# Splitting of the first expert's four w1 tiles moved earlier and shared among the scalar, vector and GpSimd engines

A Trainium2 kernel in raw Bass, reviewed for correctness before it was run.

## The reference

~~~python
import numpy as np
import jax
import jax.numpy as jnp
def _softmax(x, axis=-1):
    return jax.nn.softmax(x, axis=axis)
def _gelu(x):
    return jax.nn.gelu(x, approximate=True)
def _silu(x):
    return jax.nn.silu(x)
def _sigmoid(x):
    return jax.nn.sigmoid(x)
def _layernorm(x, axis=-1, eps=1e-05):
    m = jnp.mean(x, axis=axis, keepdims=True)
    v = jnp.var(x, axis=axis, keepdims=True)
    return (x - m) / jnp.sqrt(v + eps)
def _scatter_add(tgt, idx, src, axis=0):
    return tgt.at[idx].add(src)
def _segment_sum(src, seg, n):
    return jax.ops.segment_sum(src, seg, n)
kernel_name = 'mk_perceiver_d1_seqx_r2_97bf9a'
def setup_inputs(seed: int=0):
    np.random.seed(seed)
    _w = jnp.asarray
    def _rec_inputs():
        import jax
        import jax.numpy as jnp
        _rk = jax.random.key(seed)
        x = -0.0002928 + 1 * jax.random.normal(jax.random.fold_in(_rk, 1), (4, 128, 512), jnp.float32)
        _lenS = 128 - jax.random.randint(jax.random.fold_in(_rk, 7), (4,), 0, max(1, 128 // 4) + 1, jnp.int32)
        _lenS2 = 2048 - jax.random.randint(jax.random.fold_in(_rk, 8), (4,), 0, max(1, 2048 // 4) + 1, jnp.int32)
        _ctx_1024P = jax.random.normal(jax.random.fold_in(_rk, 11), (4, 16, 512), jnp.float32)
        _ctx_1024c = jax.random.dirichlet(jax.random.fold_in(_rk, 511), 0.3 * jnp.ones((16,), jnp.float32), (4, 2048))
        _ctx_1024t = jnp.einsum('bsk,bkd->bsd', _ctx_1024c, _ctx_1024P)
        _ctx_1024t = _ctx_1024t * jax.lax.rsqrt(jnp.mean(jnp.square(_ctx_1024t)) + 1e-12) * 0.953939
        ctx_1024 = -1.39393e-06 + 0.999914 * (_ctx_1024t + 0.3 * jax.random.normal(jax.random.fold_in(_rk, 611), (4, 2048, 512), jnp.float32))
        fside_BxS2_0 = 0.0132156 + 1.00766 * jax.random.normal(jax.random.fold_in(_rk, 12), (4, 2048), jnp.float32)
        _validS = jnp.arange(128)[None, :] < _lenS[:, None]
        _validS2 = jnp.arange(2048)[None, :] < _lenS2[:, None]
        _causal = jnp.tril(jnp.ones((128, 128), dtype=bool))
        mask_BxS2_bk0 = jnp.logical_not(jnp.broadcast_to(_validS2[:, :], (4, 2048)))
        return (x, ctx_1024, fside_BxS2_0, mask_BxS2_bk0)
    x, ctx_1024, fside_BxS2_0, mask_BxS2_bk0 = _rec_inputs()
    def _L0_xattn_setup():
        import jax, jax.numpy as jnp
        import numpy as np
        EMBED_DIM = 512
        NUM_HEADS = 16
        HEAD_DIM = EMBED_DIM // NUM_HEADS
        B, SQ, SK = (2, 1024, 1024)
        key = jax.random.key(seed)
        ks = jax.random.split(key, 10)
        s = 1.0 / np.sqrt(EMBED_DIM)
        return {'tgt': jax.random.normal(ks[0], (B, SQ, EMBED_DIM), jnp.float32), 'mem': jax.random.normal(ks[1], (B, SK, EMBED_DIM), jnp.float32), 'attn_bias': jax.random.normal(ks[2], (B, SK), jnp.float32), 'memory_key_padding_mask': jax.random.randint(ks[3], (B, SK), 0, 2).astype(bool), 'Wq_w': jax.random.normal(ks[4], (EMBED_DIM, EMBED_DIM), jnp.float32) * s, 'Wq_b': jnp.zeros((EMBED_DIM,), jnp.float32), 'Wkv_w': jax.random.normal(ks[5], (2 * EMBED_DIM, EMBED_DIM), jnp.float32) * s, 'Wkv_b': jnp.zeros((2 * EMBED_DIM,), jnp.float32), 'out_w': jax.random.normal(ks[6], (EMBED_DIM, EMBED_DIM), jnp.float32) * s, 'out_b': jnp.zeros((EMBED_DIM,), jnp.float32)}
    _L0_xattn_all = _L0_xattn_setup()
    _L0_xattn_in = {k: v for k, v in _L0_xattn_all.items() if k in ('Wq_w', 'Wq_b', 'Wkv_w', 'Wkv_b', 'out_w', 'out_b')}
    del _L0_xattn_all
    def _L0_attn_setup():
        import jax, jax.numpy as jnp
        import numpy as np
        B, T, D, H = (2, 1024, 512, 16)
        DH = D // H
        EPS = 1e-07
        HI = 1.0 - 1e-07
        def _clamp(x):
            return jnp.clip(x, EPS, HI)
        def _clamp_nan(x):
            return jnp.nan_to_num(jnp.clip(x, EPS, HI), nan=0.0)
        key = jax.random.key(seed)
        ks = jax.random.split(key, 9)
        s = 0.02
        return {'hidden_states': jax.random.normal(ks[0], (B, T, D), jnp.float32), 'Wq': jax.random.normal(ks[1], (D, D), jnp.float32) * s, 'bq': jax.random.normal(ks[2], (D,), jnp.float32) * s, 'Wk': jax.random.normal(ks[3], (D, D), jnp.float32) * s, 'bk': jax.random.normal(ks[4], (D,), jnp.float32) * s, 'Wv': jax.random.normal(ks[5], (D, D), jnp.float32) * s, 'bv': jax.random.normal(ks[6], (D,), jnp.float32) * s, 'Wo': jax.random.normal(ks[7], (D, D), jnp.float32) * s, 'bo': jax.random.normal(ks[8], (D,), jnp.float32) * s}
    _L0_attn_all = _L0_attn_setup()
    _L0_attn_in = {k: v for k, v in _L0_attn_all.items() if k in ('Wq', 'bq', 'Wk', 'bk', 'Wv', 'bv', 'Wo', 'bo')}
    del _L0_attn_all
    def _L0_ffn_setup():
        import jax, jax.numpy as jnp
        import numpy as np
        N, T, D = (4, 2048, 512)
        NUM_EXPERTS = 8
        EXPERT_CAP = 2.0
        MLP_RATIO = 4
        HIDDEN = MLP_RATIO * D
        key = jax.random.key(seed)
        k1, k2, k3, k4 = jax.random.split(key, 4)
        x = jax.random.normal(k1, (N, T, D), dtype=jnp.float32)
        gate_w = jax.random.truncated_normal(k2, -2.0, 2.0, (D, NUM_EXPERTS), dtype=jnp.float32) * 0.02
        w1 = jax.random.normal(k3, (NUM_EXPERTS, D, HIDDEN), dtype=jnp.float32) * 0.02
        w2 = jax.random.normal(k4, (NUM_EXPERTS, HIDDEN, D), dtype=jnp.float32) * 0.02
        return {'x': x, 'gate_w': gate_w, 'w1': w1, 'w2': w2}
    _L0_ffn_all = _L0_ffn_setup()
    _L0_ffn_in = {k: v for k, v in _L0_ffn_all.items() if k in ('gate_w', 'w1', 'w2')}
    del _L0_ffn_all
    return {'x': x, 'ctx_1024': ctx_1024, 'fside_BxS2_0': fside_BxS2_0, 'mask_BxS2_bk0': mask_BxS2_bk0, 'L0_xattn_Wq_w': _L0_xattn_in['Wq_w'], 'L0_xattn_Wq_b': _L0_xattn_in['Wq_b'], 'L0_xattn_Wkv_w': _L0_xattn_in['Wkv_w'], 'L0_xattn_Wkv_b': _L0_xattn_in['Wkv_b'], 'L0_xattn_out_w': _L0_xattn_in['out_w'], 'L0_xattn_out_b': _L0_xattn_in['out_b'], 'L0_attn_Wq': _L0_attn_in['Wq'], 'L0_attn_bq': _L0_attn_in['bq'], 'L0_attn_Wk': _L0_attn_in['Wk'], 'L0_attn_bk': _L0_attn_in['bk'], 'L0_attn_Wv': _L0_attn_in['Wv'], 'L0_attn_bv': _L0_attn_in['bv'], 'L0_attn_Wo': _L0_attn_in['Wo'], 'L0_attn_bo': _L0_attn_in['bo'], 'L0_ffn_gate_w': _L0_ffn_in['gate_w'], 'L0_ffn_w1': _L0_ffn_in['w1'], 'L0_ffn_w2': _L0_ffn_in['w2']}
def reference(x, ctx_1024, fside_BxS2_0, mask_BxS2_bk0, L0_xattn_Wq_w, L0_xattn_Wq_b, L0_xattn_Wkv_w, L0_xattn_Wkv_b, L0_xattn_out_w, L0_xattn_out_b, L0_attn_Wq, L0_attn_bq, L0_attn_Wk, L0_attn_bk, L0_attn_Wv, L0_attn_bv, L0_attn_Wo, L0_attn_bo, L0_ffn_gate_w, L0_ffn_w1, L0_ffn_w2):
    import jax
    import jax.numpy as jnp
    def _L0_xattn_ref(tgt, mem, attn_bias, memory_key_padding_mask, Wq_w, Wq_b, Wkv_w, Wkv_b, out_w, out_b):
        import jax, jax.numpy as jnp
        import numpy as np
        EMBED_DIM = 512
        NUM_HEADS = 16
        HEAD_DIM = EMBED_DIM // NUM_HEADS
        B, SQ, SK = (2, 1024, 1024)
        b, sq, _ = tgt.shape
        sk = mem.shape[1]
        q = (tgt @ Wq_w.T + Wq_b).reshape(b, sq, NUM_HEADS, HEAD_DIM)
        kv = (mem @ Wkv_w.T + Wkv_b).reshape(b, sk, 2, NUM_HEADS, HEAD_DIM)
        k, v = (kv[:, :, 0], kv[:, :, 1])
        scale = 1.0 / np.sqrt(HEAD_DIM)
        scores = jnp.einsum('bthd,bshd->bhts', q, k * scale)
        scores = scores + attn_bias[:, None, None, :]
        pad = jnp.where(memory_key_padding_mask, 0.0, -jnp.inf).astype(scores.dtype)
        scores = scores + pad[:, None, None, :]
        attn = jax.nn.softmax(scores, axis=-1)
        ctx = jnp.einsum('bhts,bshd->bthd', attn, v)
        out = ctx.reshape(b, sq, EMBED_DIM) @ out_w.T + out_b
        return out
    def _L0_attn_ref(hidden_states, Wq, bq, Wk, bk, Wv, bv, Wo, bo):
        import jax, jax.numpy as jnp
        import numpy as np
        B, T, D, H = (2, 1024, 512, 16)
        DH = D // H
        EPS = 1e-07
        HI = 1.0 - 1e-07
        def _clamp(x):
            return jnp.clip(x, EPS, HI)
        def _clamp_nan(x):
            return jnp.nan_to_num(jnp.clip(x, EPS, HI), nan=0.0)
        b, t, d = hidden_states.shape
        scaling = DH ** (-0.5)
        def heads(x):
            return x.reshape(b, t, H, DH).transpose(0, 2, 1, 3)
        q = _clamp_nan(heads((hidden_states @ Wq.T + bq) * scaling))
        k = _clamp_nan(heads(hidden_states @ Wk.T + bk))
        v = _clamp_nan(heads(hidden_states @ Wv.T + bv))
        attn_weights = _clamp(jnp.einsum('bhtd,bhsd->bhts', q, k))
        attn_probs = _clamp(jax.nn.softmax(attn_weights, axis=-1))
        attn_out = _clamp(jnp.einsum('bhts,bhsd->bhtd', attn_probs, v))
        attn_out = attn_out.transpose(0, 2, 1, 3).reshape(b, t, d)
        return _clamp_nan(attn_out @ Wo.T + bo)
    def _L0_ffn_ref(x, gate_w, w1, w2):
        import jax, jax.numpy as jnp
        import numpy as np
        N, T, D = (4, 2048, 512)
        NUM_EXPERTS = 8
        EXPERT_CAP = 2.0
        MLP_RATIO = 4
        HIDDEN = MLP_RATIO * D
        x = x.astype(jnp.float32)
        n, t, d = x.shape
        k = int(EXPERT_CAP * t / NUM_EXPERTS)
        scores = jnp.einsum('ntd,de->nte', x, gate_w)
        probs = jax.nn.softmax(scores, axis=-1)
        probs = jnp.transpose(probs, (0, 2, 1))
        g, m = jax.lax.top_k(probs, k)
        xin = jax.vmap(lambda xb, mb: xb[mb])(x, m)
        h = jax.nn.gelu(jnp.einsum('nekd,edf->nekf', xin, w1))
        h = jnp.einsum('nekf,efd->nekd', h, w2)
        weighted = g[..., None] * h
        flat_idx = (m + jnp.arange(n, dtype=m.dtype)[:, None, None] * t).reshape(-1)
        out = jnp.zeros((n * t, d), dtype=jnp.float32).at[flat_idx].add(weighted.reshape(-1, d))
        out = out.reshape(n, t, d)
        return out.astype(jnp.bfloat16)
    x = x + _L0_xattn_ref(_layernorm(x, axis=-1), ctx_1024, fside_BxS2_0, mask_BxS2_bk0, L0_xattn_Wq_w, L0_xattn_Wq_b, L0_xattn_Wkv_w, L0_xattn_Wkv_b, L0_xattn_out_w, L0_xattn_out_b)
    x = x + _L0_attn_ref(_layernorm(x, axis=-1), L0_attn_Wq, L0_attn_bq, L0_attn_Wk, L0_attn_bk, L0_attn_Wv, L0_attn_bv, L0_attn_Wo, L0_attn_bo)
    x = x + _L0_ffn_ref(_layernorm(x, axis=-1), L0_ffn_gate_w, L0_ffn_w1, L0_ffn_w2)
    return x
_drawn_inputs = setup_inputs
def setup_inputs(seed=0):
    import zlib
    import numpy as np
    out = dict(_drawn_inputs(seed))
    spreads = {'L0_xattn_Wq_b': (0.0, 0.392), 'L0_xattn_Wkv_b': (0.0, 0.1), 'L0_xattn_out_b': (0.0, 0.1)}
    factors = {'L0_attn_Wq': 8.0,
     'L0_attn_bq': 8.0,
     'L0_attn_Wk': 8.0,
     'L0_attn_bk': 8.0,
     'L0_attn_bv': 8.0,
     'L0_attn_bo': 5.032}
    for name, (base, spread) in spreads.items():
        noise = np.random.default_rng([zlib.crc32(name.encode()), seed]).standard_normal(out[name].shape)
        drawn = base * np.exp(spread * noise) if base else spread * noise
        out[name] = jnp.asarray(drawn.astype(out[name].dtype))
    for name, factor in factors.items():
        out[name] = (out[name] * factor).astype(out[name].dtype)
    return out
~~~

## The kernel before

This version passed the check below.

Parts that the change does not touch are left out, as marked.

~~~python
from contextlib import ExitStack
import concourse.bass as bass
from concourse import mybir
ALU = mybir.AluOpType
ACT = mybir.ActivationFunctionType
AX = mybir.AxisListType
F32 = mybir.dt.float32
F32R = mybir.dt.float32r
BF16 = mybir.dt.bfloat16
I32 = mybir.dt.int32
U8 = mybir.dt.uint8
P = 128
B, T, D = 4, 128, 512
SK = 2048
H, DH = 16, 32
KC = D // P
NCH = SK // P
NJ = B * NCH
STRIPS = P // DH
E, F = 8, 2048
CAP = 2 * T // E
FC = F // P
NQ = F // D
SLOTS = 4
HV = DH + 1
MASKED = 1.0e30
EPS_LN = 1e-5
LO, HI = 1e-7, 1.0 - 1e-7
SCALE = DH ** -0.5
def decoder_layer(nc, x, ctx_t, key_bias, key_mask, wq, bq, wk, bk, wv, bv, wo, bo,
                  sq, sbq, sk, sbk, sv, sbv, so, sbo, gate, w1, w2, out):
    with ExitStack() as ctx:
        def sb(name, shape, dt=F32):
            return ctx.enter_context(nc.sbuf_tensor(name, shape, dt))
        def sem(name):
            return ctx.enter_context(nc.semaphore(name))
        att_w = sb("att_w", [P, 8, KC, D])
        wq_s, wk_s, wv_s, wo_s, sq_s, sk_s, sv_s, so_s = (att_w[:, i] for i in range(8))
        q_wide = att_w[:, 6:8].rearrange("p i c (g t) -> p i c g t", g=KC)
        w_hi = sb("w_hi", [P, SLOTS, KC, D], F32R)
        w_lo = sb("w_lo", [P, SLOTS, KC, D], F32R)
        x_s = sb("x_s", [P, B, D])
        norm = sb("norm", [P, B, D])
# ... lines 44 to 71 left out
        def early(name, shape, dt=F32):
            return attention.enter_context(nc.sbuf_tensor(name, shape, dt))
# ... lines 74 to 80 left out
        v_s = values.enter_context(nc.sbuf_tensor("v_s", [P, B, H, HV], F32))
# ... lines 82 to 87 left out
        def first(name, shape, dt=F32):
            return start.enter_context(nc.sbuf_tensor(name, shape, dt))
# ... lines 90 to 120 left out
        ps = ctx.enter_context(nc.psum_tensor("ps", [P, 4, 512], F32))
        pk = ctx.enter_context(nc.psum_tensor("pk", [P, 512], F32))
        pv = ctx.enter_context(nc.psum_tensor("pv", [P, 512], F32))
        po = ctx.enter_context(nc.psum_tensor("po", [P, 2, 512], F32))
        banks = [ps[:, 0], ps[:, 1], ps[:, 2], ps[:, 3], pk[:], pv[:], po[:, 0], po[:, 1]]
        logits = po[:, 1, 8 * HV:8 * HV + B * E]
        rows3 = nc.dram_tensor("rows3", [NJ, 3, P], BF16, kind="Internal").ap()
# ... lines 128 to 142 left out
        normed = [sem(f"normed{i}") for i in range(5)]
        tr_mm = [sem(f"tr_mm{i}") for i in range(5)]
        tr_hi_ok = [sem(f"tr_hi_ok{i}") for i in range(5)]
        tr_lo_ok = [sem(f"tr_lo_ok{i}") for i in range(4)]
        q_mm = sem("q_mm"); q_out = sem("q_out")
        o_mm = sem("o_mm"); o_out = sem("o_out")
        q2_mm = sem("q2_mm"); k2_mm = sem("k2_mm"); v2_mm = sem("v2_mm")
        wide_ok = sem("wide_ok"); norm_hi_ok = sem("norm_hi_ok"); norm_lo_ok = sem("norm_lo_ok"); cleared = sem("cleared")
        q2_act = sem("q2_act"); q2_out = sem("q2_out"); k2_out = sem("k2_out"); v2_out = sem("v2_out")
        s2_mm = sem("s2_mm"); s2_clamped = sem("s2_clamped"); e2_ok = sem("e2_ok"); pv2_mm = sem("pv2_mm"); pv2_out = sem("pv2_out")
        o2_mm = sem("o2_mm"); o2_out = sem("o2_out")
        g_mm = sem("g_mm"); g_sub = sem("g_sub"); g_exp = sem("g_exp"); g_ok = sem("g_ok"); pt_g = sem("pt_g")
        slot_ok = sem("slot_ok"); slot_mm = sem("slot_mm"); onehot_ok = sem("onehot_ok"); weighted_ok = sem("weighted_ok")
        xin_mm = sem("xin_mm"); xin_dve = sem("xin_dve"); xin_act = sem("xin_act")
        back_mm = sem("back_mm"); back_ok = sem("back_ok")
        raw_in = [sem(f"raw_in{i}") for i in range(2 * NQ)]
        hi_ok = sem("hi_ok"); lo_ok = sem("lo_ok")
        tile_mm = sem("tile_mm")
        x_now_ok = sem("x_now_ok"); xin_hi_ok = sem("xin_hi_ok"); xin_staged = sem("xin_staged"); back_staged = sem("back_staged")
        gelu_ok = sem("gelu_ok"); ht_mm = sem("ht_mm"); ht_hi_ok = sem("ht_hi_ok"); ht_lo_ok = sem("ht_lo_ok")
        y_ok = sem("y_ok"); y_hi_ok = sem("y_hi_ok"); y_lo_ok = sem("y_lo_ok"); sc_mm = sem("sc_mm")
        rounded_ok = sem("rounded_ok"); res_ok = sem("res_ok"); stored = sem("stored")
        SPLITS = ((wq_s, 0, in_wq), (wo_s, 2, in_wo), (sq_s, 3, in_sq), (sv_s, 1, in_sv), (sk_s, 0, in_sk), (so_s, 3, in_so))
        TURN_BANKS = [[0, 1, 2, 3], [4, 5, 6, 7], [4, 5, 6, 7], [4] * 4, [4] * 4]
        V2_BANKS = [0, 1, 2, 4]
        SPLIT_AT = (0, 1, 4)
        def turned(i, b):
            return banks[TURN_BANKS[i][b]].rearrange("p (k t) -> p k t", k=KC)
        def of_batch(tensor, b):
            return tensor[:, :, b * T:(b + 1) * T]
        def chunk_j(eng, t):
            return eng.value_load(table[0:1, bass.ds(t, 1)], min_val=0, max_val=NJ - 1)
        def chunk_b(eng, t):
            return eng.value_load(table[0:1, bass.ds(t + (NJ + 1), 1)], min_val=0, max_val=B - 1)
        def last_chunk(eng):
            eng.wait_ge(table_ok, 2)
            return eng.value_load(table[0:1, 2 * (NJ + 1):2 * (NJ + 1) + 1], min_val=B - 1, max_val=NJ - 1)
        def w_tile(e, i):
            if i < NQ:
                w = w1[bass.ds(e, 1), :, i * D:(i + 1) * D]
            else:
                w = w2[bass.ds(e, 1), (i - NQ) * D:(i - NQ + 1) * D, :]
            return w.rearrange("a (k p) n -> p (a k) n", p=P)
        def prime(eng, *sems):
            for s in sems:
                eng.sem_inc(s, 1)
        block = ctx.enter_context(nc.Block())
        @block.sync
        def _(sp):
            sp.dma_start(mask_s[:], key_mask).then_inc(in_mask, 16)
            sp.dma_start(kb_s[:], key_bias).then_inc(in_mask, 16)
# ... lines 194 to 202 left out
            def load_bias(t):
                j = chunk_j(sp, t)
                sp.wait_ge(s_mm, t + 1)
                sp.dma_start(bias3[0:3, :], rows3[bass.ds(j, 1)].rearrange("a r n -> (a r) n")).then_inc(bias_in, 16)
            sp.wait_ge(rows_ok, 1)
            sp.dma_start(rows3, kb_3[:]).then_inc(rows_out, 16)
            last = last_chunk(sp)
            load_chunk(0)
            sp.dma_start(wv_s, wv.rearrange("(k p) n -> p k n", p=P)).then_inc(in_wv, 16)
            sp.wait_ge(rows_out, 16)
            sp.wait_ge(consts, 6)
            with sp.Fori(0, last) as t:
                load_bias(t)
                sp.wait_ge(v_mm, t + 2)
                load_chunk(t + 1)
            load_bias(last)
            sp.wait_ge(v_out, last + 1)
            sp.dma_start(bv_b[:], sbv.partition_broadcast(P)).then_inc(in_sb, 16)
            sp.dma_start(bo_b[:], sbo.partition_broadcast(P)).then_inc(in_sb, 16)
            sp.wait_ge(v_mm, last + 2)
            sp.wait_ge(att_lo_ok, 5)
            for i in range(2 * NQ):
                if i == 6:
                    sp.wait_ge(s2_mm, 2 * B)
                sp.dma_start(att_w[:, i], w_tile(0, i)).then_inc(raw_in[i], 16)
            with sp.Fori(1, E) as e:
                for i in range(2 * NQ):
                    sp.wait_ge(lo_ok, e * 8 + (i - 7))
                    sp.dma_start(att_w[:, i], w_tile(e, i)).then_inc(raw_in[i], 16)
            for b in range(B):
                sp.wait_ge(res_ok, b + 1)
                sp.dma_start(out[b], x_s[:, b]).then_inc(stored, 16)
            sp.wait_ge(stored, 16 * B)
        @block.gpsimd
        def _(pool):
            g = nc.gpsimd
            def inverse_roots(n):
                for b in range(B):
                    pool.wait_ge(var_ok, n * B + b + 1)
                    g.tensor_tensor(rstd[:, b:b + 1], rstd[:, b:b + 1], minus_half[:, b:b + 1], ALU.pow).then_inc(rstd_ok, 1)
            g.memset(ident[:], 0.0).then_inc(pchain, 1)
            g.memset(minus_half[:], -0.5).then_inc(pchain, 1)
            g.memset(tri[:], 1.0).then_inc(pchain, 1)
            g.memset(ones3[:], 0.0).then_inc(pchain, 1)
            g.iota(idx[:, 0:1], pattern=[[0, 1]], base=0, channel_multiplier=1,
                   allow_small_or_imprecise_dtypes=True).then_inc(consts, 1)
            g.iota(slots[:], pattern=[[1, NJ + 1]], base=0, channel_multiplier=0,
                   allow_small_or_imprecise_dtypes=True).then_inc(consts, 1)
            g.iota(iota_s[:], pattern=[[1, CAP]], base=1, channel_multiplier=0,
                   allow_small_or_imprecise_dtypes=True).then_inc(consts, 1)
            pool.wait_ge(pchain, 4)
            g.affine_select(out=ident[:], in_=ident[:], compare_op=ALU.not_equal, fill=1.0, base=0,
                            pattern=[[-1, P]], channel_multiplier=1).then_inc(consts, 1)
            g.affine_select(out=tri[:], in_=tri[:], compare_op=ALU.is_gt, fill=0.0, base=0,
                            pattern=[[1, NJ]], channel_multiplier=-1).then_inc(consts, 1)
            g.memset(bias3[:], 0.0).then_inc(consts, 1)
            g.memset(ones3[0:3, :], 1.0).then_inc(consts, 1)
            g.memset(idx[:, 5:6], 1.0).then_inc(consts, 1)
            g.memset(v_s[:, :, :, DH:HV], 1.0).then_inc(consts, 1)
            g.memset(state[:], 0.0).then_inc(consts, 1)
            g.memset(run_max[:], -MASKED).then_inc(consts, 1)
            inverse_roots(0)
            last = last_chunk(pool)
            pool.wait_ge(q_out, 4)
            with pool.Fori(0, last + 1) as t:
                b = chunk_b(pool, t)
                pool.wait_ge(s_mm, t + 1)
                g.tensor_copy(q_now[:], qt[:, bass.ds(b, 1)].rearrange("p a k n -> p (a k) n")).then_inc(q_staged, 1)
            inverse_roots(1)
            for i in range(2):
                pool.wait_ge(att_lo_ok, 5 + i)
                g.memset(att_w[:, 6 + i], 0.0).then_inc(cleared, 1)
            inverse_roots(2)
            pool.wait_ge(o2_mm, B)
            for b in range(B):
                pool.wait_ge(norm_hi_ok, b + 1)
                if b:
                    pool.wait_ge(norm_lo_ok, b)
                g.tensor_tensor(norm_lo[:, b], norm[:, b], norm_hi[:, b], ALU.subtract).then_inc(norm_lo_ok, 1)
            pool.wait_ge(norm_lo_ok, B)
            def stage_input(e):
                pool.wait_ge(tile_mm, e * 8 - 4)
                now = xin[:, :, bass.ds(e, 1)].rearrange("p k a n -> p (k a) n")
                g.tensor_copy(x_now[:], now).then_inc(x_now_ok, 1)
                g.tensor_copy(xin_hi[:], now).then_inc(x_now_ok, 1)
                pool.wait_ge(x_now_ok, e * 2)
                g.tensor_tensor(xin_lo[:], x_now[:], xin_hi[:], ALU.subtract).then_inc(xin_staged, 1)
            def stage_back(e):
                g.tensor_copy(back_now[:], back[:, bass.ds(e, 1), :].rearrange("p a n -> p (a n)")).then_inc(back_staged, 1)
            pool.wait_ge(back_ok, 4)
            stage_back(0)
            with pool.Fori(1, E) as e:
                stage_input(e)
                pool.wait_ge(sc_mm, e)
                stage_back(e)
        @block.scalar
        def _(act):
            a = nc.scalar
            prime(act, pt_act)
            def split_att(n):
                w, slot, landed = SPLITS[n]
                act.wait_ge(landed, 16)
                a.copy(w_hi[:, slot], w).then_inc(att_hi_ok, 1)
            def transposed(i, b):
                act.wait_ge(tr_mm[i], b + 1)
                a.copy(of_batch(tr_hi, b), turned(i, b)).then_inc(tr_hi_ok[i], 1)
            def k_evacuate(t):
                act.wait_ge(k_mm, t + 1)
# ... lines 311 to 313 left out
            def softmax_chunk(t, more):
# ... lines 315 to 324 left out
                act.wait_ge(pt_mm, 4 * t + 4)
                a.copy(big_b[:, 3 * KC:4 * KC].rearrange("p h k -> p (h k)"), ps[:, 3]).then_inc(pt_act, 1)
            last = last_chunk(act)
            split_att(0)
            act.dma_start(wo_s, wo.rearrange("(k p) n -> p k n", p=P)).then_inc(in_wo, 16)
            act.dma_start(bo_b[:], bo.partition_broadcast(P)).then_inc(in_bo, 16)
            for w, s, landed in ((sq, sq_s, in_sq), (sv, sv_s, in_sv), (sk, sk_s, in_sk), (so, so_s, in_so)):
                act.dma_start(s, w.rearrange("(k p) n -> p k n", p=P)).then_inc(landed, 16)
            act.dma_start(gate_s[:], gate.rearrange("(k p) e -> p k e", p=P)).then_inc(in_gate, 16)
            for b in range(B):
                transposed(0, b)
            split_att(1)
            act.wait_ge(in_cols, 80)
            k_evacuate(0)
            split_att(2)
            split_att(3)
            act.wait_ge(q_mm, KC)
            split_att(4)
            with act.Fori(0, last) as t:
                softmax_chunk(t, True)
            softmax_chunk(last, False)
            for i in (1, 2):
                for b in range(B):
                    transposed(i, b)
            for c in range(KC):
                act.wait_ge(q2_mm, c + 1)
                a.activation(qt[:, :, c], banks[4 + c].rearrange("p (b t) -> p b t", b=B), ACT.Identity,
                             bias=cols[:, 2, c:c + 1]).then_inc(q2_act, 1)
            split_att(5)
            def widen(b):
                act.wait_ge(q2_out, KC)
                act.wait_ge(cleared, min(b, 1) + 1)
                if b >= 2:
                    act.wait_ge(s2_mm, 2 * b - 2)
                for c in range(STRIPS):
                    r = slice(c * DH, (c + 1) * DH)
                    a.copy(q_wide[r, b % 2, c], qt[r, b]).then_inc(wide_ok, 1)
            for c in range(KC):
                act.wait_ge(k2_mm, c + 1)
                a.activation(kt2[:, :, c], ps[:, c].rearrange("p (b t) -> p b t", b=B), ACT.Identity,
                             bias=cols[:, 3, c:c + 1]).then_inc(q2_act, 1)
                if c in (0, 2):
                    widen(c // 2)
            def split_first(i, used):
                act.wait_ge(raw_in[i], 16)
                act.wait_ge(used, KC)
                a.copy(w_hi[:, i], att_w[:, i]).then_inc(hi_ok, 1)
            def exps2(u):
                half = big_a if u % 2 == 0 else big_b
                act.wait_ge(s2_clamped, u + 1)
                if u >= 2:
                    act.wait_ge(pv2_mm, u - 1)
                a.activation(half[:, 8:16], half[:, 0:8], ACT.Exp).then_inc(e2_ok, 1)
            def gate_transposed(b):
                act.wait_ge(tr_mm[4], b + 1)
                a.copy(tr_gate[:, b], turned(4, b)).then_inc(tr_hi_ok[4], 1)
            exps2(0)
            exps2(1)
            widen(2)
            for u in range(2 * B):
                if u + 2 < 2 * B:
                    exps2(u + 2)
                if u == 1:
                    widen(3)
                if u == 2:
                    transposed(3, 0)
                if u == 3:
                    transposed(3, 1)
                if u == 5:
                    gate_transposed(0)
                    transposed(3, 2)
                if u == 6:
                    gate_transposed(1)
                if u in SPLIT_AT:
                    i = SPLIT_AT.index(u)
                    split_first(i, (k2_mm, v2_mm, o_mm)[i])
            transposed(3, B - 1)
            split_first(3, o2_mm)
            gate_transposed(2)
            for b in range(B):
                if b == B - 1:
                    gate_transposed(3)
                act.wait_ge(normed[4], b + 1)
                a.copy(norm_hi[:, b], norm[:, b]).then_inc(norm_hi_ok, 1)
            act.wait_ge(g_sub, 1)
            a.activation(gsm[:, 2], gsm[:, 1], ACT.Exp).then_inc(g_exp, 1)
            for i in range(4):
                c = 2 * i + 1
                act.wait_ge(xin_mm, c + 1)
                a.copy(xin[:, c % 4].rearrange("p e (b s) -> p b e s", b=B)[:, 2 * (c // 4):2 * (c // 4) + 2],
                       banks[c].rearrange("p (b e s) -> p b e s", b=2, e=E)).then_inc(xin_act, 1)
            act.wait_ge(xin_dve, 4)
            act.wait_ge(xin_act, 4)
            a.copy(xin_hi[:], xin[:, :, 0]).then_inc(xin_hi_ok, 1)
            def split_hi(e, i):
                act.wait_ge(raw_in[i], e * 16 + 16)
                act.wait_ge(tile_mm, e * 8 + (i - SLOTS + 1))
                a.copy(w_hi[:, i % SLOTS], att_w[:, i]).then_inc(hi_ok, 1)
            def gelu(e, q):
                act.wait_ge(tile_mm, e * 8 + (q + 1))
                if q >= 2 or not isinstance(e, int):
                    act.wait_ge(ht_mm, e * 4 + (q - 1))
                a.activation(h_s[:, q % 2], (pk, pv)[q % 2][:], ACT.Gelu_apprx_tanh).then_inc(gelu_ok, 1)
            def transposed_hi(e, q):
                act.wait_ge(ht_mm, e * 4 + (q + 1))
                a.copy(ht_hi[:, q * 4:q * 4 + 4].rearrange("p c n -> p (c n)"), po[:, 1]).then_inc(ht_hi_ok, 1)
            def expert(e, more):
                gelu(e, 0)
# ... lines 433 to 443 left out
                if more:
                    for i in range(SLOTS):
                        split_hi(e + 1, i)
                act.wait_ge(y_ok, e + 1)
                if not isinstance(e, int) or e > 0:
                    act.wait_ge(sc_mm, e)
                a.copy(y_hi[:], y_s[:]).then_inc(y_hi_ok, 1)
            expert(0, True)
            with act.Fori(1, E - 1) as e:
# ... lines 453 to 455 left out
        def _(dve):
# ... lines 457 to 467 left out
            def normed_batch(i, b):
                ln_count[0] += 1
                dve.wait_ge(rstd_ok, ln_count[0])
                v.tensor_scalar(norm[:, b], x_s[:, b], aggr[:, b, 0:1], rstd[:, b:b + 1],
                                ALU.subtract, ALU.mult).then_inc(normed[i], 1)
            def transposed(i, b):
                dve.wait_ge(tr_hi_ok[i], b + 1)
                v.tensor_tensor(of_batch(tr_lo, b), turned(i, b), of_batch(tr_hi, b), ALU.subtract).then_inc(tr_lo_ok[i], 1)
            def split_att(n):
                w, slot, _ = SPLITS[n]
                dve.wait_ge(att_hi_ok, n + 1)
                v.tensor_tensor(w_lo[:, slot], w, w_hi[:, slot], ALU.subtract).then_inc(att_lo_ok, 1)
            def heads(ap):
                return ap.rearrange("p (g j d) -> p j g d", j=STRIPS, d=DH)
# ... lines 482 to 490 left out
            v.tensor_tensor(idx[:, 7:8], idx[:, 3:4], idx[:, 6:7], ALU.max).then_inc(act_ok, 1)
            link(v.tensor_scalar(kb_m[:], mask_s[:], 1.0, MASKED, ALU.subtract, ALU.mult))
            link(v.tensor_tensor(kb_m[:], kb_m[:], kb_s[:], ALU.add))
            link(v.tensor_copy(kb_3[:, 0], kb_m[:]))
            link(v.tensor_tensor(kb_m[:], kb_m[:], kb_3[:, 0], ALU.subtract))
            link(v.tensor_copy(kb_3[:, 1], kb_m[:]))
            link(v.tensor_tensor(kb_m[:], kb_m[:], kb_3[:, 1], ALU.subtract))
            v.tensor_copy(kb_3[:, 2], kb_m[:]).then_inc(rows_ok, 1)
            dve.wait_ge(place_mm, 1)
# ... lines 500 to 533 left out
            def softmax_chunk(t, more):
# ... lines 535 to 542 left out
                v.tensor_scalar(negm[:], mnew[:], -1.0, None, ALU.mult).then_inc(negm_ok, 1)
                v.tensor_tensor(mdiff[:], rm, mnew[:], ALU.subtract).then_inc(negm_ok, 1)
                dve.wait_ge(negm_ok, 2 * t + 2)
                v.tensor_tensor(rm, mc[:], rm, ALU.max).then_inc(loop_dve, 1)
# ... lines 547 to 573 left out
            def cross_output(b):
                dve.wait_ge(o_mm, b + 1)
                link(v.tensor_tensor(x_s[:, b], x_s[:, b], ps[:, b], ALU.add))
                statistics(b)
            for b in range(B):
                cross_output(b)
                if b:
                    normed_batch(2, b - 1)
                if b == B - 2:
                    transposed(2, 0)
            transposed(2, 1)
            normed_batch(2, B - 1)
            transposed(2, 2)
            def values_out(b):
                dst = v_s[:, b].rearrange("p (j g) d -> p j g d", j=STRIPS)[:, :, :, 0:DH]
                dve.wait_ge(v2_mm, b + 1)
                link(v.tensor_tensor(dst, heads(banks[V2_BANKS[b]]), heads(bv_b[:]), ALU.add))
                v.tensor_scalar(dst, dst, LO, HI, ALU.max, ALU.min).then_inc(v2_out, 1)
            dve.wait_ge(in_sb, 32)
            values_out(0)
            values_out(1)
            transposed(2, 3)
            values_out(2)
            for c in range(KC):
                dve.wait_ge(q2_act, c + 1)
                link(v.tensor_scalar(qt[:, :, c], qt[:, :, c], SCALE, LO, ALU.mult, ALU.max))
                v.tensor_scalar(qt[:, :, c], qt[:, :, c], HI, None, ALU.min).then_inc(q2_out, 1)
            split_att(5)
            for c in range(KC):
                dve.wait_ge(q2_act, KC + c + 1)
                v.tensor_scalar(kt2[:, :, c], kt2[:, :, c], LO, HI, ALU.max, ALU.min).then_inc(k2_out, 1)
            values_out(B - 1)
            def clamp_scores(u):
                half = big_a if u % 2 == 0 else big_b
                dve.wait_ge(s2_mm, u + 1)
                if u >= 2:
                    dve.wait_ge(e2_ok, u - 1)
                v.tensor_scalar(half[:, 0:8].rearrange("p h k -> p (h k)"),
                                ps[:, 2 * (u % 2):2 * (u % 2) + 2].rearrange("p c n -> p (c n)"),
                                LO, HI, ALU.max, ALU.min).then_inc(s2_clamped, 1)
            def normalise(u):
                b, c = u // 2, u % 2
                o3 = po[:, c, 0:8 * HV].rearrange("p (h d) -> p h d", d=HV)
                dve.wait_ge(pv2_mm, u + 1)
                if u:
                    dve.wait_ge(pv2_out, u)
                link(v.reciprocal(mc[:, 0:8], o3[:, :, DH]))
                dst = heads(norm[:, b])[:, 2 * c:2 * c + 2]
                ins = v.tensor_tensor(dst, o3[:, :, 0:DH].rearrange("p (j g) d -> p j g d", j=2),
                                      mc[:, 0:8].rearrange("p (j g) -> p j g", j=2).unsqueeze(3).broadcast_to([P, 2, KC, DH]),
                                      ALU.mult)
                ins.then_inc(pv2_out, 1)
                if c == 1:
                    dve.wait_ge(pv2_out, u + 1)
                    v.tensor_scalar(norm[:, b], norm[:, b], LO, HI, ALU.max, ALU.min).then_inc(normed[3], 1)
            def self_bias(b):
                dve.wait_ge(o2_mm, b + 1)
                link(v.tensor_tensor(norm[:, b], pv[:], bo_b[:], ALU.add))
                v.tensor_scalar(norm[:, b], norm[:, b], LO, HI, ALU.max, ALU.min).then_inc(o2_out, 1)
            def self_residual(b):
                dve.wait_ge(o2_out, b + 1)
                link(v.tensor_tensor(x_s[:, b], x_s[:, b], norm[:, b], ALU.add))
                statistics(b)
            def split_first(i):
                dve.wait_ge(hi_ok, i + 1)
                v.tensor_tensor(w_lo[:, i], att_w[:, i], w_hi[:, i], ALU.subtract).then_inc(lo_ok, 1)
            clamp_scores(0)
            clamp_scores(1)
            for u in range(2 * B):
                normalise(u)
                if u == 7:
                    self_residual(2)
                if u + 2 < 2 * B:
                    clamp_scores(u + 2)
                if u == 2:
                    transposed(3, 0)
                if u in (3, 5):
                    b = u // 2 - 1
                    self_bias(b)
                    transposed(3, b + 1)
                    self_residual(b)
                    normed_batch(4, b)
                if u == 6:
                    self_bias(2)
                if u in SPLIT_AT:
                    split_first(SPLIT_AT.index(u))
            transposed(3, 3)
            normed_batch(4, 2)
            self_bias(3)
            self_residual(3)
            normed_batch(4, 3)
            split_first(3)
            def by_batch(i):
                return gsm[:, i].rearrange("p (b e) -> p b e", b=B)
            def wide(i):
                return gred[:, i].unsqueeze(2).broadcast_to([P, B, E])
            g_psum = logits[:].rearrange("p (b e) -> p b e", b=B)
            dve.wait_ge(g_mm, B)
            link(v.tensor_reduce(gred[:, 0], g_psum, AX.X, ALU.max))
            v.tensor_tensor(by_batch(1), g_psum, wide(0), ALU.subtract).then_inc(g_sub, 1)
            dve.wait_ge(g_exp, 1)
            link(v.tensor_reduce(gred[:, 1], by_batch(2), AX.X, ALU.add))
            link(v.reciprocal(gred[:, 2], gred[:, 1]))
            v.tensor_tensor(by_batch(3), by_batch(2), wide(2), ALU.mult).then_inc(g_ok, 1)
            dve.wait_ge(pt_g, 1)
            link(v.tensor_copy(prob_t, pv[0:B * E, 0:T]))
            src = prob_t
            for r in range(CAP // 8):
                link(v.max(top8[:], src))
                link(v.match_replace(work[:, r % 2], top8[:], src, -1.0))
                src = work[:, r % 2]
            link(v.tensor_scalar(chosen[:, 0], src, 0.0, None, ALU.is_lt))
            link(v.memset(chosen[:, 2], 0.0))
            link(v.tensor_tensor_scan(chosen[:, 1], chosen[:, 0], chosen[:, 2], 0.0, ALU.add, ALU.add))
            v.tensor_tensor(chosen[:, 2], chosen[:, 0], chosen[:, 1], ALU.mult).then_inc(slot_ok, 1)
            dve.wait_ge(slot_mm, 1)
            link(v.tensor_copy(slot_t[:], pk[:, 0:B * E]))
# ... lines 691 to 701 left out
            dve.wait_ge(xin_hi_ok, 1)
            v.tensor_tensor(xin_lo[:], xin[:, :, 0], xin_hi[:], ALU.subtract).then_inc(xin_staged, 1)
            for i in range(2):
                dve.wait_ge(back_mm, i + 1)
                v.tensor_reduce(gcol[:, 4 * i:4 * i + 4], (pk, pv)[i][:].rearrange("p (e t) -> p e t", e=4), AX.X, ALU.add).then_inc(back_ok, 1)
                v.tensor_scalar(back[:, 4 * i:4 * i + 4].rearrange("p e t -> p (e t)"), (pk, pv)[i][:], 0.0, None, ALU.is_gt).then_inc(back_ok, 1)
            def split_lo(e, i):
                dve.wait_ge(hi_ok, e * 8 + (i + 1))
                v.tensor_tensor(w_lo[:, i % SLOTS], att_w[:, i], w_hi[:, i % SLOTS], ALU.subtract).then_inc(lo_ok, 1)
            def transposed_lo(e, q):
                dve.wait_ge(ht_hi_ok, e * 4 + (q + 1))
                part = slice(q * 4, q * 4 + 4)
                v.tensor_tensor(ht_lo[:, part].rearrange("p c n -> p (c n)"), po[:, 1],
                                ht_hi[:, part].rearrange("p c n -> p (c n)"), ALU.subtract).then_inc(ht_lo_ok, 1)
            def expert(e, more):
                for q in range(NQ):
                    split_lo(e, NQ + q)
                    transposed_lo(e, q)
                if more:
                    for i in range(SLOTS - 1):
                        split_lo(e + 1, i)
                dve.wait_ge(tile_mm, e * 8 + 8)
                if isinstance(e, int) and e == 0:
                    dve.wait_ge(back_ok, 4)
                else:
                    dve.wait_ge(y_lo_ok, e)
                v.tensor_tensor(y_s[:], po[:, 0], gcol[:, bass.ds(e, 1)].broadcast_to([P, D]), ALU.mult).then_inc(y_ok, 1)
                if more:
                    split_lo(e + 1, SLOTS - 1)
                dve.wait_ge(y_hi_ok, e + 1)
                v.tensor_tensor(y_lo[:], y_s[:], y_hi[:], ALU.subtract).then_inc(y_lo_ok, 1)
            expert(0, True)
            with dve.Fori(1, E - 1) as e:
# ... lines 735 to 742 left out
        def _(pe):
            mm = nc.tensor.matmul
            def k_project(t):
                pe.wait_ge(ctx_in, t * 16 + 16)
                if not isinstance(t, int):
                    pe.wait_ge(k_out, t)
                for g in range(KC):
# ... lines 750 to 752 left out
            def v_project(t, k):
                if k == 0 and not isinstance(t, int):
                    pe.wait_ge(v_out, t)
                ins = mm(pv[:], ctx_s[:, k], wv_s[:, k], start=k == 0, stop=k == KC - 1, skip_group_check=True)
# ... lines 757 to 767 left out
            def project_t(slot, dst, done):
                for g in range(KC):
                    cols_g = slice(g * P, (g + 1) * P)
                    product(dst[g], [(w[:, slot, k, cols_g], t[:, k]) for k in range(KC)
                                     for w, t in ((w_hi, tr_hi), (w_lo, tr_hi), (w_hi, tr_lo))]).then_inc(done, 1)
            def project(slot, b, dst, done):
                now = slice(b * T, (b + 1) * T)
                product(dst, [(t[:, k, now], w[:, slot, k]) for k in range(KC)
                              for w, t in ((w_hi, tr_hi), (w_lo, tr_hi), (w_hi, tr_lo))]).then_inc(done, 1)
            prime(pe, v_mm, s_mm)
            pe.wait_ge(consts, 11)
# ... lines 779 to 804 left out
            def values(t, c):
# ... lines 806 to 808 left out
                if c < 3:
                    pe.wait_ge(pt_dve, t * 3 + (c + 2))
                else:
                    pe.wait_ge(pt_act, t + 2)
                for h in range(c * KC, (c + 1) * KC):
# ... lines 814 to 843 left out
            def cross_project(b):
                pe.wait_ge(tr_lo_ok[1], b + 1)
                project(2, b, banks[b], o_mm)
            def values_project(b):
                pe.wait_ge(tr_lo_ok[2], b + 1)
                project(1, b, banks[V2_BANKS[b]], v2_mm)
            pe.wait_ge(tr_lo_ok[1], B)
            cross_project(0)
# ... lines 852 to 864 left out
            pe.wait_ge(v2_out, B - 1)
            project_t(0, banks[0:4], k2_mm)
            pe.wait_ge(q2_act, 1)
            values_project(3)
# ... lines 869 to 884 left out
            def value2(u, n):
                b, c = u // 2, u % 2
                half = big_a if c == 0 else big_b
                return mm(po[:, c, n * HV:(n + 1) * HV], half[:, 8 + n], v_s[:, b, 8 * c + n], start=True, stop=True)
            def unit(u):
# ... lines 890 to 900 left out
            def out_project(b):
                pe.wait_ge(tr_lo_ok[3], b + 1)
                pe.wait_ge(att_lo_ok, 6)
                if b:
                    pe.wait_ge(o2_out, b)
                project(3, b, pv[:], o2_mm)
            def turn_out(b):
                if b == 1:
# ... lines 909 to 957 left out
            for c in range(8):
                k, pair = c % 4, c // 4
                for b in (2 * pair, 2 * pair + 1):
                    for part in (norm_hi, norm_lo):
                        ins = mm(banks[c][:, (b % 2) * E * CAP:(b % 2 + 1) * E * CAP], part[:, b, k * P:(k + 1) * P],
                                 onehot[:, b].rearrange("p e s -> p (e s)"), start=part is norm_hi, stop=part is norm_lo,
                                 skip_group_check=True)
                ins.then_inc(xin_mm, 1)
            pe.wait_ge(weighted_ok, 1)
            pe.wait_ge(xin_dve, 4)
            pe.wait_ge(xin_act, 4)
            for e in range(E):
                ins = nc.tensor.transpose((pk, pv)[e // 4][:, (e % 4) * T:(e % 4 + 1) * T], weighted[:, e].rearrange("p b s -> p (b s)"), ident[:])
                if e % 4 == 3:
                    ins.then_inc(back_mm, 1)
            pe.wait_ge(back_ok, 4)
            def passes(dst, left_hi, left_lo, slot, q, start):
                terms = [(l[:, c], r[:, slot, c - q]) for c in range(q, q + KC)
                         for l, r in ((left_hi, w_hi), (left_hi, w_lo), (left_lo, w_hi))]
                for i, (l, r) in enumerate(terms):
                    ins = mm(dst, l, r, start=start and i == 0, stop=i == len(terms) - 1, skip_group_check=True)
                return ins
            def hidden(e, q):
                if q == 0:
                    pe.wait_ge(xin_staged, e + 1)
                pe.wait_ge(lo_ok, e * 8 + (q + 1))
                if q >= 2 or not isinstance(e, int):
                    pe.wait_ge(gelu_ok, e * 4 + (q - 1))
                passes((pk, pv)[q % 2][:], xin_hi, xin_lo, q % SLOTS, 0, True).then_inc(tile_mm, 1)
            def turn(e, q):
                pe.wait_ge(gelu_ok, e * 4 + (q + 1))
                if q or not isinstance(e, int):
                    pe.wait_ge(ht_lo_ok, e * 4 + q)
                for c in range(KC):
                    ins = nc.tensor.transpose(po[:, 1, c * P:(c + 1) * P], h_s[:, q % 2, c * P:(c + 1) * P], ident[:])
                ins.then_inc(ht_mm, 1)
            def expert_out(e, q):
                pe.wait_ge(lo_ok, e * 8 + (NQ + q + 1))
                pe.wait_ge(ht_lo_ok, e * 4 + (q + 1))
                if q == 0 and not isinstance(e, int):
                    pe.wait_ge(y_ok, e)
                passes(po[:, 0], ht_hi, ht_lo, q % SLOTS, q * KC, q == 0).then_inc(tile_mm, 1)
            def scatter(e):
                pe.wait_ge(back_staged, e + 1)
                pe.wait_ge(y_lo_ok, e + 1)
                first = isinstance(e, int) and e == 0
                for b in range(B):
                    r = slice(b * CAP, (b + 1) * CAP)
                    for y in (y_hi, y_lo):
                        ins = mm(ps[:, b], back_now[r], y[r], start=first and y is y_hi, stop=False, skip_group_check=True)
                ins.then_inc(sc_mm, 1)
            def expert(e, before):
# ... lines 1010 to 1027 left out
_INS = ["x", "ctx_t", "key_bias", "key_mask", "wq", "bq", "wk", "bk", "wv", "bv", "wo", "bo",
        "sq", "sbq", "sk", "sbk", "sv", "sbv", "so", "sbo", "gate", "w1", "w2"]
def kernel(**inputs):
# ... lines 1031 to 1054 left out
    for name in _INS:
        v = np.ascontiguousarray(laid[name])
        arrays[f"in_{name}"] = v
        args.append(nc.dram_tensor(f"in_{name}", v.shape, mybir.dt.from_np(v.dtype), kind="ExternalInput").ap())
    args.append(nc.dram_tensor("out", (B, T, D), F32, kind="ExternalOutput").ap())
# ... lines 1060 to 1063 left out
~~~

## The change

The first expert's four w1 tiles must be split into a rounded high part and a remainder before its hidden matmuls can start. This version splits them in the order in which the w_hi/w_lo slots become free: slot 2 during the self-attention K evacuation, then slots 0 and 1. Slot 3 goes to GpSimd, which is otherwise idle after computing norm_lo, so the scalar and vector engines lose that work from their tail. The hidden matmuls of expert 0 wait through a small table, SPLIT_BY, that follows the new order, and the weight loader waits for all four splits before it refills the raw tiles.

~~~diff
--- before.py
+++ after.py
@@ -164,9 +164,9 @@
         rounded_ok = sem("rounded_ok"); res_ok = sem("res_ok"); stored = sem("stored")
         SPLITS = ((wq_s, 0, in_wq), (wo_s, 2, in_wo), (sq_s, 3, in_sq), (sv_s, 1, in_sv), (sk_s, 0, in_sk), (so_s, 3, in_so))
         TURN_BANKS = [[0, 1, 2, 3], [4, 5, 6, 7], [4, 5, 6, 7], [4] * 4, [4] * 4]
         V2_BANKS = [0, 1, 2, 4]
-        SPLIT_AT = (0, 1, 4)
+        SPLIT_BY = [2, 3, 3, 4]
         def turned(i, b):
             return banks[TURN_BANKS[i][b]].rearrange("p (k t) -> p k t", k=KC)
         def of_batch(tensor, b):
             return tensor[:, :, b * T:(b + 1) * T]
@@ -224,8 +224,9 @@
             for i in range(2 * NQ):
                 if i == 6:
                     sp.wait_ge(s2_mm, 2 * B)
                 sp.dma_start(att_w[:, i], w_tile(0, i)).then_inc(raw_in[i], 16)
+            sp.wait_ge(lo_ok, SLOTS)
             with sp.Fori(1, E) as e:
                 for i in range(2 * NQ):
                     sp.wait_ge(lo_ok, e * 8 + (i - 7))
                     sp.dma_start(att_w[:, i], w_tile(e, i)).then_inc(raw_in[i], 16)
@@ -279,8 +280,14 @@
                 if b:
                     pool.wait_ge(norm_lo_ok, b)
                 g.tensor_tensor(norm_lo[:, b], norm[:, b], norm_hi[:, b], ALU.subtract).then_inc(norm_lo_ok, 1)
             pool.wait_ge(norm_lo_ok, B)
+            pool.wait_ge(raw_in[3], 16)
+            pool.wait_ge(lo_ok, 3)
+            g.tensor_copy(w_hi[:, 3], att_w[:, 3]).then_inc(hi_ok, 1)
+            pool.wait_ge(hi_ok, 4)
+            g.tensor_tensor(w_lo[:, 3], att_w[:, 3], w_hi[:, 3], ALU.subtract).then_inc(lo_ok, 1)
+            pool.wait_ge(lo_ok, 4)
             def stage_input(e):
                 pool.wait_ge(tile_mm, e * 8 - 4)
                 now = xin[:, :, bass.ds(e, 1)].rearrange("p k a n -> p (k a) n")
                 g.tensor_copy(x_now[:], now).then_inc(x_now_ok, 1)
@@ -350,8 +357,12 @@
                 act.wait_ge(q2_mm, c + 1)
                 a.activation(qt[:, :, c], banks[4 + c].rearrange("p (b t) -> p b t", b=B), ACT.Identity,
                              bias=cols[:, 2, c:c + 1]).then_inc(q2_act, 1)
             split_att(5)
+            def split_first(i, used):
+                act.wait_ge(raw_in[i], 16)
+                act.wait_ge(used, KC)
+                a.copy(w_hi[:, i], att_w[:, i]).then_inc(hi_ok, 1)
             def widen(b):
                 act.wait_ge(q2_out, KC)
                 act.wait_ge(cleared, min(b, 1) + 1)
                 if b >= 2:
@@ -362,14 +373,14 @@
             for c in range(KC):
                 act.wait_ge(k2_mm, c + 1)
                 a.activation(kt2[:, :, c], ps[:, c].rearrange("p (b t) -> p b t", b=B), ACT.Identity,
                              bias=cols[:, 3, c:c + 1]).then_inc(q2_act, 1)
-                if c in (0, 2):
-                    widen(c // 2)
-            def split_first(i, used):
-                act.wait_ge(raw_in[i], 16)
-                act.wait_ge(used, KC)
-                a.copy(w_hi[:, i], att_w[:, i]).then_inc(hi_ok, 1)
+                if c == 1:
+                    split_first(2, o_mm)
+                else:
+                    if c < 3:
+                        widen(c // 2)
+            split_first(0, k2_mm)
             def exps2(u):
                 half = big_a if u % 2 == 0 else big_b
                 act.wait_ge(s2_clamped, u + 1)
                 if u >= 2:
@@ -380,8 +391,9 @@
                 a.copy(tr_gate[:, b], turned(4, b)).then_inc(tr_hi_ok[4], 1)
             exps2(0)
             exps2(1)
             widen(2)
+            split_first(1, v2_mm)
             for u in range(2 * B):
                 if u + 2 < 2 * B:
                     exps2(u + 2)
                 if u == 1:
@@ -394,13 +406,9 @@
                     gate_transposed(0)
                     transposed(3, 2)
                 if u == 6:
                     gate_transposed(1)
-                if u in SPLIT_AT:
-                    i = SPLIT_AT.index(u)
-                    split_first(i, (k2_mm, v2_mm, o_mm)[i])
             transposed(3, B - 1)
-            split_first(3, o2_mm)
             gate_transposed(2)
             for b in range(B):
                 if b == B - 1:
                     gate_transposed(3)
@@ -597,12 +605,17 @@
             for c in range(KC):
                 dve.wait_ge(q2_act, c + 1)
                 link(v.tensor_scalar(qt[:, :, c], qt[:, :, c], SCALE, LO, ALU.mult, ALU.max))
                 v.tensor_scalar(qt[:, :, c], qt[:, :, c], HI, None, ALU.min).then_inc(q2_out, 1)
+            def split_first(n, i):
+                dve.wait_ge(hi_ok, n + 1)
+                v.tensor_tensor(w_lo[:, i], att_w[:, i], w_hi[:, i], ALU.subtract).then_inc(lo_ok, 1)
             split_att(5)
             for c in range(KC):
                 dve.wait_ge(q2_act, KC + c + 1)
                 v.tensor_scalar(kt2[:, :, c], kt2[:, :, c], LO, HI, ALU.max, ALU.min).then_inc(k2_out, 1)
+                if c == 1:
+                    split_first(0, 2)
             values_out(B - 1)
             def clamp_scores(u):
                 half = big_a if u % 2 == 0 else big_b
                 dve.wait_ge(s2_mm, u + 1)
@@ -633,13 +646,11 @@
             def self_residual(b):
                 dve.wait_ge(o2_out, b + 1)
                 link(v.tensor_tensor(x_s[:, b], x_s[:, b], norm[:, b], ALU.add))
                 statistics(b)
-            def split_first(i):
-                dve.wait_ge(hi_ok, i + 1)
-                v.tensor_tensor(w_lo[:, i], att_w[:, i], w_hi[:, i], ALU.subtract).then_inc(lo_ok, 1)
             clamp_scores(0)
             clamp_scores(1)
+            split_first(1, 0)
             for u in range(2 * B):
                 normalise(u)
                 if u == 7:
                     self_residual(2)
@@ -654,16 +665,15 @@
                     self_residual(b)
                     normed_batch(4, b)
                 if u == 6:
                     self_bias(2)
-                if u in SPLIT_AT:
-                    split_first(SPLIT_AT.index(u))
+                if u == 0:
+                    split_first(2, 1)
             transposed(3, 3)
             normed_batch(4, 2)
             self_bias(3)
             self_residual(3)
             normed_batch(4, 3)
-            split_first(3)
             def by_batch(i):
                 return gsm[:, i].rearrange("p (b e) -> p b e", b=B)
             def wide(i):
                 return gred[:, i].unsqueeze(2).broadcast_to([P, B, E])
@@ -979,9 +989,9 @@
                 return ins
             def hidden(e, q):
                 if q == 0:
                     pe.wait_ge(xin_staged, e + 1)
-                pe.wait_ge(lo_ok, e * 8 + (q + 1))
+                pe.wait_ge(lo_ok, SPLIT_BY[q] if isinstance(e, int) and e == 0 else e * 8 + (q + 1))
                 if q >= 2 or not isinstance(e, int):
                     pe.wait_ge(gelu_ok, e * 4 + (q - 1))
                 passes((pk, pv)[q % 2][:], xin_hi, xin_lo, q % SLOTS, 0, True).then_inc(tile_mm, 1)
             def turn(e, q):
~~~

## The check

The check is the build for the chip, then a run in the instruction-level simulator with its race detector on. The run must end, and the outputs must be finite and agree with the reference within bounds. The ways it can end:

A. it passes
B. a data race: two accesses to the same memory (SBUF, PSUM or DRAM) that nothing orders, a PSUM bank conflict among them
C. a semaphore race: a wait that different increments can meet, or an increment or clear that is not ordered with a wait and can change what the wait sees
D. deadlock or hang: instructions wait on each other for ever, whether the build finds the cycle, the simulator stops, or the run times out
E. NaN or inf turns up in an output or on the way
F. wrong values: finite, but they differ from the reference by more than the check allows
G. a read of memory that was never written or still holds another tile's data, or an access out of bounds
H. the build refuses the kernel: no space, an operand or instruction that the hardware rules do not allow, or a check of the builder such as low-precision accumulation
I. the chip stops the program with an error

## The review, before the run

**Slot reuse.** SPLITS puts wo in slot 2, sk in slot 0, sv in slot 1 and so in slot 3. The new calls wait `o_mm`, `k2_mm` and `v2_mm` at KC = 4 before overwriting slots 2, 0 and 1. GpSimd has already passed `pool.wait_ge(o2_mm, B)` and `att_lo_ok` 6 before it writes slot 3. Safe.

**Raw tiles.** Each copy into `w_hi` waits its own `raw_in[i]` at 16. The loader issues tiles 0–5 after `att_lo_ok` 5, independently of the new waits. Safe.

**Deadlock.**
- ACT's slot 2 copy follows the K evacuation c = 1. DVE waits for it after clamping c = 1.
- Slot 0 is split before `exps2(0)`, and DVE waits for it after `clamp_scores(1)`.
- Slot 1 is split after `widen(2)`, which needs only `s2_mm` 2. DVE waits for it at u = 0.
- GpSimd then waits `lo_ok` 3, and nothing earlier depends on its result.
- `widen(0)` and `widen(1)` still run at c = 0 and c = 2.

No cycle found.

**Order table.** The lo parts finish in the order 2, 0, 1, 3, so waits of 2, 3, 3, 4 for q = 0..3 are right if increments arrive in that order. The loader's new `sp.wait_ge(lo_ok, SLOTS)` is needed for the same reason.

**Dtypes and numerics.** GpSimd already does this copy and subtract for `xin_hi`/`xin_lo`, all in SBUF. The values are unchanged.

**Least trusted: `hi_ok` and `lo_ok` now have two incrementing engines.** Previously ACT alone raised `hi_ok` and DVE alone raised `lo_ok`, so a count identified a tile. Now the fourth increment of each should come from GpSimd.

The early side is ordered. `pool.wait_ge(lo_ok, 3)` puts GpSimd's increment after ACT's three and DVE's three.

The late side needs ACT's fifth `hi_ok` increment, `split_hi(0, 4)`, to follow GpSimd's. That call waits `raw_in[4]` and `tile_mm` ≥ 0·8 + (4 − 4 + 1) = 1. The first `tile_mm` comes from `hidden(0, 0)`, which waits `xin_staged` 1 and `lo_ok` SPLIT_BY[0] = 2. The `xin_staged` chain is DVE, ACT, PE, and its last link to GpSimd is `norm_lo_ok`, which precedes the slot 3 work. No shown wait makes ACT, DVE or PE follow GpSimd's copy before `hidden(0, 3)` asks for `lo_ok` 4.

A permitted schedule therefore is:
1. GpSimd is delayed after `pool.wait_ge(lo_ok, 3)`; `hi_ok` = 3 and `lo_ok` = 3.
2. `hidden(0, 0)` passes on 2 and raises `tile_mm` to 1.
3. ACT's `split_hi(0, 4)` raises `hi_ok` to 4.
4. GpSimd's `pool.wait_ge(hi_ok, 4)` is then met by ACT's tile 4, and need not mean that its own slot 3 copy has landed.
5. `hidden(0, 1)` passes on 3, so `split_hi(0, 5)` can raise `hi_ok` to 5.
6. DVE's `split_lo(0, 4)` accepts 5 and raises `lo_ok` to 4, which lets `hidden(0, 3)` and the loader through without slot 3.

The final `pool.wait_ge(lo_ok, 4)` holds only GpSimd, so it does not close this.

Hidden lines of the expert bodies could add an order, for example if PE ran `hidden(0, 3)` before anything that ACT needs for tile 4. The visible chain limits this: `gelu(0, 3)` needs `ht_mm` 2, `turn(0, 1)` needs `ht_lo_ok` 1, and DVE runs `split_lo(0, 4)` before `transposed_lo(0, 0)`. So ACT must issue `split_hi(0, 4)` before `gelu(0, 3)`.

In simulated time the gate softmax and top-k probably leave GpSimd ample slack, so values would come out right. A detector that judges ordering should still object to the semaphore. `xin_staged` also has two incrementing engines, but there `stage_input` waits `tile_mm` 4, which follows DVE's increment.

Chances: A 0.21, B 0.08, C 0.65, D 0.02, E 0.005, F 0.015, G 0.005, H 0.01, I 0.005.

Forecast: C

## The result

The version failed with a semaphore race.

~~~text
SemaphoreRace: Activation (I-649) increments semaphore 209:hi_ok from 4 to 5 and is not ordered after Pool (I-364)'s wait for it >= 4, which can be met by Pool (I-362) (incremented it to 4) and also by this update: on hardware the wait may pass after either.
~~~

## The repair

A later version passed the same check. Against the failing version:

~~~diff
--- before.py
+++ after.py
@@ -159,19 +159,18 @@
         hi_ok = sem("hi_ok"); lo_ok = sem("lo_ok")
         tile_mm = sem("tile_mm")
         x_now_ok = sem("x_now_ok"); xin_hi_ok = sem("xin_hi_ok"); xin_staged = sem("xin_staged"); back_staged = sem("back_staged")
         gelu_ok = sem("gelu_ok"); ht_mm = sem("ht_mm"); ht_hi_ok = sem("ht_hi_ok"); ht_lo_ok = sem("ht_lo_ok")
         y_ok = sem("y_ok"); y_hi_ok = sem("y_hi_ok"); y_lo_ok = sem("y_lo_ok"); sc_mm = sem("sc_mm")
         rounded_ok = sem("rounded_ok"); res_ok = sem("res_ok"); stored = sem("stored")
         SPLITS = ((wq_s, 0, in_wq), (wo_s, 2, in_wo), (sq_s, 3, in_sq), (sv_s, 1, in_sv), (sk_s, 0, in_sk), (so_s, 3, in_so))
         TURN_BANKS = [[0, 1, 2, 3], [4, 5, 6, 7], [4, 5, 6, 7], [4] * 4, [4] * 4]
         V2_BANKS = [0, 1, 2, 4]
-        SPLIT_BY = [2, 3, 3, 4]
         def turned(i, b):
             return banks[TURN_BANKS[i][b]].rearrange("p (k t) -> p k t", k=KC)
         def of_batch(tensor, b):
             return tensor[:, :, b * T:(b + 1) * T]
         def chunk_j(eng, t):
             return eng.value_load(table[0:1, bass.ds(t, 1)], min_val=0, max_val=NJ - 1)
         def chunk_b(eng, t):
             return eng.value_load(table[0:1, bass.ds(t + (NJ + 1), 1)], min_val=0, max_val=B - 1)
         def last_chunk(eng):
@@ -984,19 +983,19 @@
             def passes(dst, left_hi, left_lo, slot, q, start):
                 terms = [(l[:, c], r[:, slot, c - q]) for c in range(q, q + KC)
                          for l, r in ((left_hi, w_hi), (left_hi, w_lo), (left_lo, w_hi))]
                 for i, (l, r) in enumerate(terms):
                     ins = mm(dst, l, r, start=start and i == 0, stop=i == len(terms) - 1, skip_group_check=True)
                 return ins
             def hidden(e, q):
                 if q == 0:
                     pe.wait_ge(xin_staged, e + 1)
-                pe.wait_ge(lo_ok, SPLIT_BY[q] if isinstance(e, int) and e == 0 else e * 8 + (q + 1))
+                pe.wait_ge(lo_ok, SLOTS if isinstance(e, int) and e == 0 else e * 8 + (q + 1))
                 if q >= 2 or not isinstance(e, int):
                     pe.wait_ge(gelu_ok, e * 4 + (q - 1))
                 passes((pk, pv)[q % 2][:], xin_hi, xin_lo, q % SLOTS, 0, True).then_inc(tile_mm, 1)
             def turn(e, q):
                 pe.wait_ge(gelu_ok, e * 4 + (q + 1))
                 if q or not isinstance(e, int):
                     pe.wait_ge(ht_lo_ok, e * 4 + q)
                 for c in range(KC):
                     ins = nc.tensor.transpose(po[:, 1, c * P:(c + 1) * P], h_s[:, q % 2, c * P:(c + 1) * P], ident[:])
~~~

## Which parts matter

Each of these was run through the same check:

- only the part of the repair at lines 993 to 993 (from `pe.wait_ge(lo_ok, SPLIT_BY[q] if isinstance(e, int) and e == 0 else e `) of the failing version: passed the check

## Why

**The fault.** The change gives `hi_ok` a second incrementing engine. ACT raises it three times through `split_first`: slot 2, then slot 0, then slot 1. GpSimd then waits `pool.wait_ge(lo_ok, 3)`, copies tile 3 with `g.tensor_copy(w_hi[:, 3], att_w[:, 3]).then_inc(hi_ok, 1)`, and waits `pool.wait_ge(hi_ok, 4)` before its subtract. In the simulated run the copy is Pool I-362, which "incremented it to 4".

ACT's next increment is its own fourth and the fifth overall. DVE's `split_lo(0, 4)` waits for the value 5, so this increment belongs to tile 4, made by `split_hi(0, 4)`. It is the update "from 4 to 5" (Activation I-649).

Something must order that update after GpSimd's own increment, as an order after GpSimd's wait would. Otherwise the fourth increment could be ACT's, and the wait would no longer prove that GpSimd's own copy has finished. `split_hi(0, 4)` waits `raw_in[4]` at 16 and `tile_mm` at 0·8 + (4 − 4 + 1) = 1. The first `tile_mm` comes from `hidden(0, 0)`, which waits `xin_staged` at 1 and `lo_ok` at `SPLIT_BY[0]` = 2.

Two is reached by DVE alone, from slots 2 and 0. The first `xin_staged` comes from DVE. GpSimd's last contribution on that route is `norm_lo_ok`, which precedes its slot 3 work in program order. So no chain leads from GpSimd's wait to ACT's update, as the message says.

**The repair.** The line that matters is the wait in `hidden`, where `SPLIT_BY[q]` becomes `SLOTS`. `hidden(0, 0)` now waits for `lo_ok` 4.

Only GpSimd can supply the fourth increment:
- DVE has three before the expert phase.
- DVE's next is `split_lo(0, 4)`, which needs `hi_ok` 5.
- `hi_ok` 5 needs ACT's tile 4 copy, which needs `tile_mm` 1.
- `tile_mm` 1 comes from `hidden(0, 0)` itself.

GpSimd's `lo_ok` increment sits on its subtract, after its `hi_ok` wait. The order is now: GpSimd's wait, its subtract, `lo_ok` 4, `hidden(0, 0)`, `tile_mm` 1, ACT's update. This is a real ordering, so it cures the race rather than silencing the check.

It adds no cycle. GpSimd's slot 3 work stands before `stage_input` in code order and waits on nothing that `hidden` produces.

The part run decides: with only this line changed, the version passed. Deleting the `SPLIT_BY` table is tidying, since nothing reads it afterwards. The same line also makes `lo_ok` 4 unambiguous for PE, for the loader's `sp.wait_ge(lo_ok, SLOTS)` and for GpSimd's last wait.

**Not settled.** One message is printed, so it is not shown whether the detector would also have objected to `lo_ok`. The cost is that expert 0's first matmuls wait for all four splits; its size is not shown. Giving GpSimd's copy a semaphore of its own for its `hi_ok` wait might also work, but the counts on `hi_ok` and `lo_ok` would need rework (not run).

## On a chip

Harm is possible but not shown: if GpSimd ran late, ACT's increment could meet its wait, and by the code `lo_ok` could reach 4 without slot 3, so `hidden(0, 3)` could multiply by stale slot 3 contents in `w_lo`, and in `w_hi` too if the left-out expert code lets `split_hi(0, 5)` run before that matmul. This rests on the code and on the tool's remark that on hardware the wait may pass after either; in the simulated run GpSimd's increment came first. For the Pool pair alone the harm is less certain: both instructions cover the same partitions, while the Trainium skill's GPSIMD Engine Reference describes stale reads across different cores.

## The review in hindsight

The review named the fault and the letter. The deciding step was to ask what puts ACT's next `hi_ok` increment after GpSimd's wait, and to follow `split_hi(0, 4)` back through `tile_mm` 1 and `hidden(0, 0)` to `SPLIT_BY[0]` = 2, which DVE meets alone. Step 4 of its schedule is the race that the tool reported, and it had set aside `xin_staged` with a sound order.

There are two small flaws. "ACT's fifth `hi_ok` increment, `split_hi(0, 4)`" miscounts: it is ACT's fourth and the fifth overall, as the schedule itself uses it.

The passage "So ACT must issue `split_hi(0, 4)` before `gelu(0, 3)`" is true but does not exclude the escape it was meant to limit. `gelu(0, 3)` follows `hidden(0, 3)`, so ACT's tile 4 copy could still have been ordered after `hidden(0, 3)`, for instance behind `transposed_hi(0, 0)`, if PE ran its first `turn` after that matmul. The order inside ACT's and PE's expert bodies is left out above, so the run closed this point.

## What to carry to other kernels

When work that raises a counting semaphore moves to a second engine, a count alone need not say which engine's work is done. For each wait, check that the wanted increments come first, and that the next increment from the other engine is ordered after all of them or after the wait has passed. A consumer threshold set below the full count, to start early, can leave this order without a link; here, raising the wait of `hidden(0, 0)` from 2 to 4, in a line that also raised the next two from 3 to 4, supplied it.
